# A change to a kernel

A Trainium2 kernel in raw Bass for eight cores. Each change is traced through the code before it is run; then its result is given, and at the end why.

## The inputs

From the reference program:

~~~python
kernel_name = 'mk_decoder_preln_d2_seqx_r2_6e9c13'
~~~

The reference program's inputs, by name, type and shape, before any split over the cores:

~~~text
x: float32 [8, 100, 512]
ctx_768: float32 [8, 722, 384]
L0_attn_time_decay: float32 [512]
L0_attn_time_first: float32 [512]
L0_attn_w_tk: float32 [512, 512]
L0_attn_w_tv: float32 [512, 512]
L0_attn_w_tr: float32 [512, 512]
L0_attn_w_ck: float32 [512, 2048]
L0_attn_w_cv: float32 [2048, 512]
L0_attn_w_cr: float32 [512, 512]
L0_attn_ln1_g: float32 [512]
L0_attn_ln1_b: float32 [512]
L0_attn_ln2_g: float32 [512]
L0_attn_ln2_b: float32 [512]
L0_attn_mix_k: float32 [1, 1, 512]
L0_attn_mix_v: float32 [1, 1, 512]
L0_attn_mix_r: float32 [1, 1, 512]
L0_attn_cmix_k: float32 [1, 1, 512]
L0_attn_cmix_r: float32 [1, 1, 512]
L0_xattn_Wq: float32 [512, 512]
L0_xattn_bq: float32 [512]
L0_xattn_Wk: float32 [384, 512]
L0_xattn_bk: float32 [512]
L0_xattn_Wv: float32 [384, 512]
L0_xattn_bv: float32 [512]
L0_xattn_Wo: float32 [512, 512]
L0_xattn_bo: float32 [512]
L0_ffn_centroids: float32 [8, 512]
L0_ffn_W1: float32 [8, 512, 2048]
L0_ffn_b1: float32 [8, 2048]
L0_ffn_W2: float32 [8, 2048, 512]
L0_ffn_b2: float32 [8, 512]
L1_attn_weight_q: float32 [512, 512]
L1_attn_weight_k: float32 [512, 512]
L1_attn_weight_v: float32 [512, 512]
L1_attn_theta: float32 [512]
L1_xattn_Wq: float32 [512, 1024]
L1_xattn_Wk: float32 [384, 1024]
L1_xattn_Wv: float32 [384, 1024]
L1_xattn_Wo: float32 [1024, 512]
L1_xattn_bo: float32 [512]
L1_ffn_qweights: int32 [6, 512, 512]
L1_ffn_scales: float32 [6, 512, 32]
L1_ffn_biases: float32 [6, 512]
L1_ffn_lora_a: float32 [6, 32, 512]
L1_ffn_lora_b: float32 [6, 512, 32]
L1_ffn_ln_gamma: float32 [3, 512]
L1_ffn_ln_beta: float32 [3, 512]
~~~

## The kernel

This version passes the check below. Parts that the changes do not touch are left out, as marked.

~~~python
from contextlib import ExitStack
import concourse.bass as bass
from concourse import mybir
from concourse.alu_op_type import AluOpType as ALU
F32, F32R, I32 = mybir.dt.float32, mybir.dt.float32r, mybir.dt.int32
ACT = mybir.ActivationFunctionType
AX = mybir.AxisListType
CORES = 8
P = 128
B, S, C = 8, 100, 512
KC = C // P
NKV, CKV = 722, 384
# ... lines 13 to 19 left out
E = 8
NJ = FF // C
LAYERS = 6
GROUP, RANK = 16, 32
EPS, NEG_INF, CLAMP = 1e-5, -1e38, 1e4
RING = 7
PAIRS = 3
PROBS = 6
AHEAD = 3
PARAMS = [("time_decay", KC), ("time_first", KC), ("ln1_g", KC), ("ln1_b", KC), ("ln2_g", KC), ("ln2_b", KC),
# ... lines 30 to 35 left out
    N_PARAMS += _w
def mlp_order(experts):
    n, lag = experts * NJ, 2 if experts == 1 else 3
    order = [(0, s) for s in range(lag)]
    for s in range(n):
        if s + lag < n:
            order.append((0, s + lag))
# ... lines 43 to 51 stand in the diff
    blocks += [("kv", "xWk1"), ("kv", "xWv0"), ("kv", "xWv1")]
    blocks += [("w", "xWq0"), ("w", "xWq1"), ("w", "xWo0"), ("w", "xWo1")]
    for i in range(LAYERS):
        blocks += [("q", i), ("scale", i)]
    return blocks
STREAM = stream()
AT = {b: i for i, b in enumerate(STREAM)}
# ... lines 59 to 64 stand in the diff
    for b, block in enumerate(STREAM):
        if block in last:
            after[b] = AT[last[block]]
            at[b] = at[after[b]]
    return at, after
PLACE, AFTER = places()
class Steps:
    def __init__(self, eng, sem):
        self.eng, self.sem, self.n = eng, sem, 0
# ... lines 74 to 76 left out
    def settle(self):
        self.eng.wait_ge(self.sem, self.n)
class Core:
    def __init__(self, nc, ctx, d):
        self.nc, self.d, self.ctx = nc, d, ctx
        self.sems = {}
        self.ps = ctx.enter_context(nc.psum_tensor("ps", [P, 8, 512], F32))
        sb = lambda n, shape, dt=F32: ctx.enter_context(nc.sbuf_tensor(n, shape, dt))
# ... lines 85 to 104 left out
        (self.ring,), (self.ring_low,) = self.shared([("ring", [P, RING, KC, C], F32)], [("ring_low", [P, RING, KC, C], F32R)])
        self.load = [self.sem(f"block_load{i}") for i in range(RING)]
        self.loads = []
        seen = [0] * RING
        for b, (kind, _) in enumerate(STREAM):
# ... lines 110 to 121 left out
    def sem(self, name):
        if name not in self.sems:
            self.sems[name] = self.ctx.enter_context(self.nc.semaphore(name))
        return self.sems[name]
    def col(self, name, i=0, n=1):
        return self.par[:, COL[name] + i:COL[name] + i + n]
# ... lines 128 to 131 left out
    def load_block(self, sp, b):
        if b >= RING:
            sp.wait_ge(*self.free[AFTER[b]])
        kind, what = STREAM[b]
        sem, d = self.load[PLACE[b]], self.d
        if kind == "w":
            sp.dma_start(self.slot(b), d["w"][d["w_at"][what]].rearrange("p (k n) -> p k n", n=C)).then_inc(sem, 16)
        elif kind == "kv":
            sp.dma_start(self.slot(b)[:, 0:KX], d["kv"][d["kv_at"][what]].rearrange("p (k n) -> p k n", n=C)).then_inc(sem, 16)
        elif kind == "q":
            sp.dma_start(self.slot(b).bitcast(I32), d["qw"][what].rearrange("p (k n) -> p k n", n=C)).then_inc(sem, 16)
        else:
            n = P // GROUP
            for k in range(KC):
                part = d["scales"][what, n * k:n * k + n, :].unsqueeze(1).to_broadcast([n, GROUP, C])
                sp.dma_start(self.slot(b)[:, k], part).then_inc(sem, 16)
def spread(cols, n=S):
    return cols.unsqueeze(2).to_broadcast([cols.shape[0], cols.shape[1], n])
def norm(m, dve, own, src, dst, eps=EPS):
    m.norms += 1
    own(dve.bn_stats(m.stat[:, :], src))
    own.settle()
    own(dve.bn_aggr(m.mv[:, :], m.stat[:, :]))
    own.settle()
    dve.tensor_scalar(m.mv[:, 1:2], m.mv[:, 1:2], eps, None, ALU.add).then_inc(m.sem("norm_var"), 1)
    dve.wait_ge(m.sem("norm_rstd"), m.norms)
    return dve.tensor_scalar(dst, src, m.mv[:, 0:1], m.rstd[:, 0:1], ALU.subtract, ALU.mult)
# ... lines 159 to 164 left out
def to_channels(m, pe, src, bank, chunks=KC):
# ... lines 166 to 168 left out
def turned(m, bank, chunks=KC):
    return m.ps[:, bank, 0:chunks * S].rearrange("p (k s) -> p k s", s=S)
# ... lines 171 to 177 left out
def linear_tokens(m, pe, b, src, bank, start=True, stop=True):
# ... lines 179 to 182 left out
def mix_tokens(m, dve, own, h, step, wanted, done):
    own.settle()
    own(dve.tensor_tensor(step, h[:, :, 1:], h[:, :, 0:S], ALU.subtract))
    own.settle()
    for to, mix in wanted:
        for k in range(KC):
            dve.scalar_tensor_tensor(to[:, k], step[:, k], m.col(mix, k), h[:, k, 0:S], ALU.mult, ALU.add).then_inc(m.sem(done), 1)
class TimeMix:
    def __init__(self, m, sb, mixes, state):
# ... lines 192 to 194 left out
        self.k, self.v, self.r, self.mx, self.qq, self.aa, self.t, self.f, self.top = state
        self.blocks = [AT["w", n] for n in ("w_tk", "w_tv", "w_tr")]
        for i, b in enumerate(self.blocks):
            m.free[b] = (m.sem("tm_mm"), i + 1)
    def tensor(self, pe, beside):
        m = self.m
        pe.wait_ge(m.sem("const_load"), 16)
        keep_warm(m, pe, 7, 8)
        pe.wait_ge(m.sem("tm_norm"), 1)
        to_channels(m, pe, m.xn, 3).then_inc(m.sem("tm_turn"), 1)
        keep_warm(m, pe, 7, 12)
        for i, b in enumerate(self.blocks):
            if i == 2:
                beside()
            pe.wait_ge(m.sem("tm_mixed"), KC * (i + 1))
            linear_channels(m, pe, b, self.a[:, i], i).then_inc(m.sem("tm_mm"), 1)
    def tensor_back(self, pe):
        m = self.m
        pe.wait_ge(m.sem("tm_ry"), 1)
        for k in range(KC):
            last = pe.transpose(m.ps[0:S, 3, k * P:(k + 1) * P], self.a[:, 0, k, :], m.ident[:, :])
        last.then_inc(m.sem("tm_back"), 1)
# ... lines 217 to 222 stand in the diff
        act.activation(self.v[:, :, :], turned(m, 1), ACT.Copy).then_inc(m.sem("tm_v"), 1)
        beside(1)
        act.wait_ge(m.sem("wkv_diff"), 2)
        act.activation(self.qq[:, :, :], self.qq[:, :, :], ACT.Ln).then_inc(m.sem("wkv_exp"), 1)
        beside(2)
        act.wait_ge(m.sem("wkv_diff"), 3)
        act.activation(self.t[:, :, :, :], self.t[:, :, :, :], ACT.Exp).then_inc(m.sem("wkv_exp"), 1)
        act.wait_ge(m.sem("tm_mm"), 3)
        act.activation(self.r[:, :, :], turned(m, 2), ACT.Exp, scale=-1.0).then_inc(m.sem("tm_v"), 1)
        beside(3)
        act.wait_ge(m.sem("wkv_diff"), 4)
        act.activation(self.f[:, :, :, :], self.f[:, :, :, :], ACT.Exp).then_inc(m.sem("wkv_exp"), 1)
        beside(4)
    def vector(self, dve, own):
        m = self.m
        own(dve.memset(self.h[:, :, 0:1], 0.0))
        own(dve.memset(self.mx[:, :, 0:1], NEG_INF))
# ... lines 240 to 243 left out
        own.settle()
        norm(m, dve, own, m.u[:, :], m.xn[:, :]).then_inc(m.sem("tm_norm"), 1)
        dve.wait_ge(m.sem("param_load"), 16)
        dve.wait_ge(m.sem("tm_turn"), 1)
        for k in range(KC):
            own(dve.tensor_scalar(self.h[:, k, 1:], m.ps[:, 3, k * S:(k + 1) * S], m.col("ln1_g", k), m.col("ln1_b", k),
                                  ALU.mult, ALU.add))
        mix_tokens(m, dve, own, self.h, self.b[:, 0], [(self.a[:, i], n) for i, n in enumerate(("mix_k", "mix_v", "mix_r"))],
# ... lines 252 to 263 stand in the diff
        own(dve.tensor_tensor(t[:, 1], k_[:, :, :], top[:, :, :], ALU.subtract))
        own.settle()
        dve.engine_nop().then_inc(m.sem("wkv_diff"), 1)
        dve.wait_ge(m.sem("wkv_exp"), 1)
        for c in range(KC):
            own(dve.tensor_tensor_scan(qq[:, c, 1:], t[:, 0, c, :], t[:, 1, c, :], 1.0, ALU.mult, ALU.add))
        own.settle()
        dve.engine_nop().then_inc(m.sem("wkv_diff"), 1)
        dve.wait_ge(m.sem("wkv_exp"), 2)
        own(dve.tensor_tensor(mx[:, :, :], mx[:, :, :], qq[:, :, :], ALU.add))
        own.settle()
        own(dve.tensor_tensor(top[:, :, :], mx[:, :, 0:S], k_[:, :, :], ALU.max))
        own.settle()
        own(dve.tensor_tensor(t[:, 0], mx[:, :, 0:S], top[:, :, :], ALU.subtract))
# ... lines 278 to 289 stand in the diff
        dve.wait_ge(m.sem("tm_v"), 1)
        own(dve.tensor_tensor(t[:, 1], t[:, 1], self.v[:, :, :], ALU.mult))
        own.settle()
        for c in range(KC):
            own(dve.tensor_tensor_scan(aa[:, c, 1:], t[:, 0, c, :], t[:, 1, c, :], 0.0, ALU.mult, ALU.add))
        dve.wait_ge(m.sem("wkv_exp"), 4)
        dve.wait_ge(m.sem("tm_v"), 2)
        own(dve.tensor_tensor(top[:, :, :], f[:, 0], f[:, 1], ALU.add))
        own.settle()
        own(dve.scalar_tensor_tensor(top[:, :, :], self.r[:, :, :], 1.0, top[:, :, :], ALU.add, ALU.mult))
        own(dve.tensor_tensor(f[:, 0], f[:, 0], aa[:, :, 0:S], ALU.mult))
        own(dve.tensor_tensor(f[:, 1], f[:, 1], self.v[:, :, :], ALU.mult))
        own.settle()
        own(dve.reciprocal(top[:, :, :], top[:, :, :]))
        own(dve.tensor_tensor(f[:, 0], f[:, 0], f[:, 1], ALU.add))
        own.settle()
        dve.wait_ge(m.sem("tm_mm"), 3)
        dve.tensor_tensor(self.a[:, 0], f[:, 0], top[:, :, :], ALU.mult).then_inc(m.sem("tm_ry"), 1)
        dve.wait_ge(m.sem("tm_back"), 1)
        own(dve.tensor_tensor(m.u[:, :], m.ps[0:S, 3, :], m.u[:, :], ALU.add))
        own.settle()
class WideMLP:
    A_BANK, T_BANK, Y_BANK = 0, 2, 4
    def __init__(self, m, name, experts, pairs, bufs, relu, plain=None):
# ... lines 314 to 317 left out
        self.lag = 2 if relu else 3
        self.order = mlp_order(experts)
        self.index = {o: i for i, o in enumerate(self.order)}
        self.raw = [AT["w", (name, second, s)] for second, s in self.order]
        self.hs, self.hb, self.hg, self.hp = bufs
        for i, b in enumerate(self.raw):
            m.free[b] = (self.sem("a_mm"), i + 1) if i < self.whole else self.split(i)
    def sem(self, n):
        return self.m.sem(f"{self.name}_{n}")
    def hidden(self, t):
        return (self.hb if self.relu else self.hg)[:, t % 2]
    def split(self, i, what="low"):
        n, at = divmod(i - self.whole, PAIRS)
        return self.sem(f"w_{what}{at}"), n + 1
    def pair(self, i):
        return self.pairs[:, (i - self.whole) % PAIRS]
    def used(self, i):
        second, s = self.order[i]
        return (self.sem("b_mm") if second else self.sem("a_mm")), s + 1
    def high(self, act, i, part=slice(0, KC)):
# ... lines 338 to 342 left out
        ins = act.activation(self.pair(i)[:, 0, part], m.slot(self.raw[i])[:, part], ACT.Copy)
        if part.stop == KC:
            ins.then_inc(self.split(i, "high")[0], 1)
    def low(self, eng, i):
        m = self.m
        eng.wait_ge(*self.split(i, "high"))
        eng.tensor_tensor(self.pair(i)[:, 1], m.slot(self.raw[i]), self.pair(i)[:, 0].bitcast(F32),
                          ALU.subtract).then_inc(self.split(i)[0], 1)
# ... lines 351 to 362 left out
    def tensor(self, pe, beside):
        m, n = self.m, self.n
        for s in range(-2, n + self.lag - 2):
            if s + 2 < n:
                t = s + 2
                if t >= 2:
                    pe.wait_ge(self.sem("evac"), t - 1)
                self.product(pe, self.A_BANK + t % 2, m.xp, self.index[0, t], True, True).then_inc(self.sem("a_mm"), 1)
            if 0 <= s + 1 < n:
                t = s + 1
                pe.wait_ge(self.sem("evac"), t + 1)
                if t >= 2:
                    pe.wait_ge(self.sem("hb"), t - 1)
                to_channels(m, pe, self.hs[:, t % 2], self.T_BANK + t % 2).then_inc(self.sem("turn"), 1)
            beside(s)
            b = s - self.lag + 2
            if b >= 0:
                e, j = divmod(b, NJ)
                pe.wait_ge(self.sem("h_low"), b + 1)
                if j == 0 and e >= 2:
                    pe.wait_ge(self.sem("y"), e - 1)
                self.product(pe, self.Y_BANK + e % 2, self.hp[:, b % 2], self.index[1, b], j == 0, j == NJ - 1
                             ).then_inc(self.sem("b_mm"), 1)
    def evac(self, act, t):
# ... lines 387 to 390 left out
        act.activation(self.hs[:, t % 2], m.ps[0:S, self.A_BANK + t % 2, :], ACT.Relu if self.relu else ACT.Copy
                       ).then_inc(self.sem("evac"), 1)
    def activate(self, act, t):
# ... lines 394 to 396 left out
        if self.relu:
            act.wait_ge(self.sem("turn"), t + 1)
            act.activation(self.hb[:, t % 2], turned(m, self.T_BANK + t % 2), ACT.Square).then_inc(self.sem("hb"), 1)
# ... lines 400 to 404 left out
    def round(self, act, t):
# ... lines 406 to 408 left out
        if t in self.fast:
            ins = act.activation(self.hp[:, t % 2, 0], self.hidden(t), ACT.Copy)
# ... lines 411 to 413 left out
    def split_vector(self, dve, t):
# ... lines 415 to 417 left out
        dve.tensor_tensor(self.hp[:, t % 2, 1], self.hidden(t), self.hp[:, t % 2, 0].bitcast(F32),
                          ALU.subtract).then_inc(self.sem("h_low"), 1)
    def scalar(self, act):
        n = self.n
        blocks = len(self.order)
        done = PAIRS
        for s in range(-2, n):
            if s >= -1 and s != 1 and done < blocks:
                self.high(act, done)
                done += 1
            if s >= 0 and s not in self.fast:
                self.round(act, s)
            if s + 2 < n:
                self.evac(act, s + 2)
            if s >= 0 and done < blocks:
                self.high(act, done)
                done += 1
            if 0 <= s + 1 < n:
                self.activate(act, s + 1)
    def vector(self, dve, finish, beside):
        m, n = self.m, self.n
        blocks = len(self.order)
        done = PAIRS
        def bias(t):
# ... lines 442 to 444 left out
            dve.tensor_tensor(self.hb[:, t % 2], turned(m, self.T_BANK + t % 2), spread(m.col("b1", t * KC, KC)),
                              ALU.add).then_inc(self.sem("hb"), 1)
# ... lines 447 to 464 left out
    def gpsimd(self, pool, own, beside):
        for t in range(self.n):
# ... lines 467 to 469 left out
            pool.tensor_tensor(self.hp[:, t % 2, 1], self.hg[:, t % 2], self.hp[:, t % 2, 0].bitcast(F32),
                               ALU.subtract).then_inc(self.sem("h_low"), 1)
            beside(t)
def split_tokens_scalar(m, act, src, ready, name):
    act.wait_ge(*ready)
    act.activation(m.xp[:, 0], src, ACT.Copy).then_inc(m.sem(f"{name}_x_high"), 1)
def split_tokens_vector(m, dve, src, name):
    dve.wait_ge(m.sem(f"{name}_x_high"), 1)
    dve.tensor_tensor(m.xp[:, 1], src, m.xp[:, 0].bitcast(F32), ALU.subtract).then_inc(m.sem(f"{name}_x_low"), 1)
class NarrowMLP(WideMLP):
    def scalar(self, act, gate):
        self.high(act, 2)
        self.high(act, 3)
        self.evac(act, 0)
        self.high(act, 4)
        self.evac(act, 1)
        self.activate(act, 0)
        gate()
        self.evac(act, 2)
        self.high(act, 5)
        self.activate(act, 1)
        self.high(act, 6)
        self.evac(act, 3)
        self.activate(act, 2)
        self.high(act, 7)
        self.activate(act, 3)
# ... lines 496 to 508 left out
class ChannelMix:
    GATE_BANK = 5
    def __init__(self, m, sb, tm, mlp):
        self.m, self.mlp = m, mlp
# ... lines 513 to 515 left out
        self.cr = AT["w", "w_cr"]
        m.free[self.cr] = (m.sem("cm_cr"), 1)
    def tensor(self, pe, ahead):
        m = self.m
        pe.wait_ge(m.sem("cm_norm"), 1)
        to_channels(m, pe, m.xn, 3).then_inc(m.sem("cm_turn"), 1)
        ahead(pe)
        def gate(s):
            if s != -1:
                return
            pe.wait_ge(m.sem("cm_mixed"), 2 * KC)
            linear_tokens(m, pe, self.cr, self.a[:, 2], self.GATE_BANK).then_inc(m.sem("cm_cr"), 1)
        pe.wait_ge(m.sem("cm_mixed"), KC)
        self.mlp.tensor(pe, gate)
    def scalar(self, act, ahead):
        m = self.m
        split_tokens_scalar(m, act, self.a[:, 1], (m.sem("cm_mixed"), KC), "L0")
        ahead()
        def gate():
            act.wait_ge(m.sem("cm_cr"), 1)
            act.wait_ge(m.sem("L0_x_low"), 1)
            act.activation(self.gate, m.ps[0:S, self.GATE_BANK, :], ACT.Exp, scale=-1.0).then_inc(m.sem("cm_exp"), 1)
        self.mlp.scalar(act, gate)
# ... lines 539 to 562 left out
class KeysValues:
    def __init__(self, m, name, D, wk, wv, kt, vv, bias, banks, high=None):
        self.banks, self.highs = banks, high
        self.m, self.name, self.D, self.kt, self.vv, self.bias = m, name, D, kt, vv, bias
# ... lines 567 to 578 left out
    def high(self, act, b):
# ... lines 580 to 583 left out
        act.activation(self.highs[:, b % 2], m.slot(self.w[b])[:, 0:KX], ACT.Copy).then_inc(m.sem(f"{self.name}_w_high"), 1)
    def low(self, dve, b):
        m = self.m
        dve.wait_ge(m.sem(f"{self.name}_w_high"), b + 1)
        dve.tensor_tensor(m.ring_low[:, PLACE[self.w[b]], 0:KX], m.slot(self.w[b])[:, 0:KX], self.highs[:, b % 2].bitcast(F32),
                          ALU.subtract).then_inc(m.sem(f"{self.name}_w_low"), 1)
# ... lines 590 to 623 left out
    def scalar(self, act, lo, hi):
        m = self.m
        for g in range(lo, hi):
            what, i, _, j = self.groups[g]
            act.wait_ge(m.sem(f"{self.name}_kv_mm"), g + 1)
            bank = self.banks[g % len(self.banks)]
            if what == "k":
                n, c = divmod(j, KC)
                part = KPARTS[n]
                to, of = self.kt[:, i * KC + c, part], m.ps[:, bank, 0:part.stop - part.start]
                if self.bias:
                    ins = act.activation(to, of, ACT.Identity, bias=m.col("bk", c))
                else:
                    ins = act.activation(to, of, ACT.Copy)
            else:
                if g == self.keys:
                    act.wait_ge(m.sem(f"{self.name}_pad"), 1)
                hs, n = C // self.D, self.rows(j)
                ins = act.activation(self.vv[0:n, j, i * hs:(i + 1) * hs, :],
                                     m.ps[0:n, bank, :].rearrange("p (h d) -> p h d", d=self.D), ACT.Copy)
            ins.then_inc(m.sem(f"{self.name}_kv"), 1)
    def vector_pad(self, dve):
        dve.memset(self.vv[:, KVC - 1], 0.0).then_inc(self.m.sem(f"{self.name}_pad"), 1)
class Attention:
# ... lines 648 to 650 left out
    def __init__(self, m, name, D, kv, clip, pick, bufs):
        self.m, self.name, self.D, self.kv, self.clip, self.pick = m, name, D, kv, clip, pick
# ... lines 653 to 656 left out
    def sem(self, n):
        return self.m.sem(f"{self.name}_{n}")
# ... lines 659 to 680 left out
    def tensor(self, pe, fill):
        m, D = self.m, self.D
        pe.wait_ge(m.sem("probs_pad"), 1)
        def score(p):
# ... lines 685 to 688 left out
            for n, part in enumerate((slice(0, self.width), slice(self.width, NKV))):
                for j in range(2):
                    rows = slice(j * P // 2, (j + 1) * P // 2)
                    last = pe.matmul(self.scores(j)[:, n, 0:part.stop - part.start], self.qh[rows, p, :], self.kv.kt[rows, c, part],
# ... lines 693 to 695 left out
        def turn(p):
            for b, part in enumerate(self.TURNS):
                if p >= 1:
                    pe.wait_ge(*self.copied(p - 1, b))
                for t in range(part.start, part.stop):
# ... lines 701 to 703 left out
                    at = (t - part.start) * S
                    last = pe.transpose(m.ps[:, self.T_BANK + b, at:at + S], self.pr[:, self.slot(p, j), k * P:(k + 1) * P],
                                        m.ident[0:S, 0:S])
                last.then_inc(self.sem("turn"), 1)
        def out(p):
# ... lines 709 to 712 left out
            at, c = (p % 2 * D, p // 2) if self.clip else (0, p % KC)
            for k in range(KVC):
                for j in range(2):
                    r = at + j * P // 2
                    last = pe.matmul(m.ps[r:r + D, self.O_BANK, c * S:(c + 1) * S], self.kv.vv[:, k, self.head(p, j), :],
                                     self.pt[:, j * KVC + k, :], start=k == 0, stop=k == KVC - 1)
            last.then_inc(self.sem("o_mm"), 1)
        def values():
            pe.wait_ge(self.sem("kv"), len(self.kv.groups))
            pe.wait_ge(self.sem("pad"), 1)
# ... lines 723 to 730 stand in the diff
                values()
            if i >= lag + 1:
                out(i - lag - 1)
            if i >= lag:
                turn(i - lag)
        pe.wait_ge(self.sem("rec"), 1)
# ... lines 737 to 749 left out
    def scalar(self, act, extra=None):
        m = self.m
        def evac(p, b):
            to, of = self.turned_bank(act, p, b)
            act.activation(to, of, ACT.Copy).then_inc(self.sem("pt_act"), 1)
        def bounds(p):
            act.wait_ge(self.sem("scores"), 2 * p + 2)
            part = slice(self.slot(p, 0), self.slot(p, 0) + 2)
            act.activation(m.bound[:, part, 0], m.nmax[:, part, 0], ACT.Exp, bias=m.low_clamp[:, :]).then_inc(self.sem("bound"), 1)
        def exp(p, j):
            row = self.probs(p, j)
            if self.clip:
                act.activation(row, row, ACT.Exp, bias=self.nmax(p, j), scale=-1.0).then_inc(self.sem("exp"), 1)
            else:
                act.wait_ge(self.sem("scores"), 2 * p + j + 1)
                act.activation(row, row, ACT.Exp, bias=self.nmax(p, j), scale=-1.0, accum_out=self.sums(p, j)
                               ).then_inc(self.sem("exp"), 1)
        lag = 2 if self.clip else 1
        for i in range(self.N + lag):
            if self.clip:
                if i >= lag:
                    for b in range(3):
                        evac(i - lag, b)
# ... lines 773 to 776 left out
            else:
                if i < self.N:
                    exp(i, 0)
                if i >= lag:
                    evac(i - lag, 0)
                if i < self.N:
                    exp(i, 1)
                if i >= lag:
                    evac(i - lag, 2)
            if extra:
                extra(i)
        for i in range(self.parts):
            act.wait_ge(self.sem("spread_mm"), 1)
            act.activation(self.qh[:, i * KC:(i + 1) * KC], turned(m, self.S_BANK + i), ACT.Copy).then_inc(self.sem("spread"), 1)
    def vector(self, dve, own, extra=None):
# ... lines 792 to 800 left out
        def clip(p, j):
            dve.wait_ge(self.sem("exp"), 2 * p + j + 1)
            row = self.probs(p, j)
            dve.tensor_scalar(row, row, m.bound[:, self.slot(p, j)], None, ALU.max, ALU.add, accum_out=self.sums(p, j)
# ... lines 805 to 811 left out
        for i in range(self.N + 1):
# ... lines 813 to 821 left out
            if not self.clip:
                if i == KC + 1:
                    dve.wait_ge(self.sem("o_mm"), KC)
                    dve.tensor_copy(self.ot[:, 0:KC], turned(m, self.O_BANK)).then_inc(self.sem("half"), 1)
# ... lines 826 to 831 left out
        if not self.clip:
            dve.wait_ge(self.sem("half"), 1)
            dve.wait_ge(self.sem("spread"), 1)
# ... lines 835 to 837 left out
        dve.wait_ge(self.sem("spread"), self.parts)
        ins = dve.tensor_tensor(self.ot[:, part], turned(m, self.O_BANK), self.qh[:, part], ALU.mult)
        if self.clip:
            own(ins)
            own.settle()
            ins = dve.tensor_tensor(self.ot[:, part], self.ot[:, part], spread(m.col("bv", 0, KC)), ALU.add)
        ins.then_inc(self.sem("ot"), 1)
class CrossAttention:
    def __init__(self, m, name, D, wq, wo, kv, biases, pick, bufs):
        self.m, self.name, self.D, self.wq, self.wo, self.biases = m, name, D, wq, wo, biases
        self.core = Attention(m, name, D, kv, biases, pick, bufs)
        self.qh, self.ot = self.core.qh, self.core.ot
        self.q_banks = (7,) if biases else (7, 6)
        self.parts = len(wq)
        for i in range(self.parts):
            m.free[wq[i]] = (self.sem("q_mm"), i + 1)
            m.free[wo[i]] = (self.sem("out_mm"), i + 1)
    def sem(self, n):
        return self.m.sem(f"{self.name}_{n}")
    def tensor(self, pe, fill):
        m = self.m
        pe.wait_ge(self.sem("norm"), 1)
        to_channels(m, pe, m.xn, 3).then_inc(self.sem("x_turn"), 1)
        fill(0)
        pe.wait_ge(self.sem("xt"), 1)
# ... lines 863 to 869 stand in the diff
            linear_tokens(m, pe, b, self.ot[:, i * KC:(i + 1) * KC], 3, i == 0, i == self.parts - 1).then_inc(self.sem("out_mm"), 1)
    def scalar(self, act, fill, extra):
        m = self.m
        act.wait_ge(self.sem("x_turn"), 1)
        act.activation(m.xt[:, :, :], turned(m, 3), ACT.Copy).then_inc(self.sem("xt"), 1)
        fill()
        self.core.scalar(act, extra)
    def vector(self, dve, own, extra=None):
# ... lines 878 to 880 left out
        own(dve.tensor_tensor(m.x[:, :], m.x[:, :], m.bo_row[:, :], ALU.add))
        if self.biases:
            own32 = m.col("own32", 0, 4)
            own(dve.scalar_tensor_tensor(m.own_rows[:, :], own32[:, 0:2], -1.0, own32[:, 2:4], ALU.mult, ALU.subtract))
            own.settle()
        for i in range(self.parts):
            dve.wait_ge(self.sem("q_mm"), i + 1)
            q = turned(m, self.q_banks[i])
            if self.biases:
                own(dve.memset(self.core.spare(), CLAMP))
                for p in range(2 * KC):
                    c, v = divmod(p, 2)
                    dve.tensor_scalar(self.qh[:, p, :], q[:, c, :], m.col("bq", c), m.own_rows[:, v:v + 1], ALU.add, ALU.mult
# ... lines 894 to 896 left out
        self.core.vector(dve, own, extra)
        dve.wait_ge(self.sem("out_mm"), self.parts)
        own(dve.tensor_tensor(m.x[:, :], m.ps[0:S, 3, :], m.x[:, :], ALU.add))
        own.settle()
class Experts:
    def __init__(self, m, sb, mlp):
        self.m, self.mlp = m, mlp
        self.cen = sb("cen", [P, KC, E])
        self.b2 = sb("b2", [E, C])
        self.before = sb("before", [S, E, E])
# ... lines 907 to 910 left out
    def sync(self, sp):
        m = self.m
        sp.dma_start(self.cen[:, :, :], m.d["centroids"]).then_inc(m.sem("gate_load"), 16)
        sp.dma_start(self.b2[:, :], m.d["b2"]).then_inc(m.sem("gate_load"), 16)
        sp.dma_start(self.before[:, :, :], m.d["before"]).then_inc(m.sem("gate_load"), 16)
    def tensor(self, pe):
        m = self.m
        pe.wait_ge(m.sem("moe_norm"), 1)
        to_channels(m, pe, m.xn, 3).then_inc(m.sem("moe_x_turn"), 1)
        keep_warm(m, pe, 7, 5)
        pe.wait_ge(m.sem("moe_xt"), 1)
        pe.wait_ge(m.sem("gate_load"), 48)
        for k in range(KC):
            last = pe.matmul(m.ps[0:S, 7, 0:E], m.xt[:, k, :], self.cen[:, k, :], start=k == 0, stop=k == KC - 1)
        last.then_inc(m.sem("gate_mm"), 1)
        pe.wait_ge(m.sem("moe_x_low"), 1)
        def biases(s):
            if s == 2:
                pe.wait_ge(m.sem("gates"), 1)
                pe.transpose(m.ps[0:E, 7, 0:S], self.rank[:, :], m.ident[0:S, 0:S]).then_inc(m.sem("gate_mm"), 1)
            elif s == 4:
                pe.wait_ge(m.sem("gate_t"), 1)
                pe.matmul(m.ps[0:S, 6, :], self.gt[:, :], self.b2[:, :], start=True, stop=True).then_inc(m.sem("gate_mm"), 1)
        self.mlp.tensor(pe, biases)
    def scalar(self, act):
        m = self.m
        split_tokens_scalar(m, act, turned(m, 3), (m.sem("moe_x_turn"), 1), "moe")
        act.activation(m.xt[:, :, :], turned(m, 3), ACT.Copy).then_inc(m.sem("moe_xt"), 1)
        act.wait_ge(m.sem("gate_mm"), 1)
        act.activation(self.sc[:, :], m.ps[0:S, 7, 0:E], ACT.Exp, scale=-1.0).then_inc(m.sem("gate_exp"), 1)
        act.wait_ge(m.sem("a_exp"), H)
        act.activation(m.nmax[:, 0], m.low_clamp[:, :], ACT.Gelu)
        self.mlp.scalar(act)
    def gpsimd(self, pool, own, beside):
        self.mlp.gpsimd(pool, own, beside)
    def gpsimd_ahead(self, pool):
        for i in range(PAIRS):
            self.mlp.low(pool, i)
    def vector(self, dve, own, at_end):
# ... lines 950 to 952 left out
        split_tokens_vector(m, dve, m.xt[:, :, :], "moe")
        sc, rank = self.sc, self.rank
        def step(ins):
            own(ins)
            own.settle()
        dve.wait_ge(m.sem("gate_load"), 48)
        dve.wait_ge(m.sem("gate_exp"), 1)
        step(dve.tensor_scalar(sc[:, :], sc[:, :], 1.0, None, ALU.add))
        step(dve.reciprocal(sc[:, :], sc[:, :]))
        mine = sc[:, :].unsqueeze(2).to_broadcast([S, E, E])
        other = sc[:, :].unsqueeze(1).to_broadcast([S, E, E])
# ... lines 964 to 966 left out
        step(dve.tensor_tensor(self.cmp[:, :, :], self.cmp[:, :, :], self.eq[:, :, :], ALU.add))
        step(dve.tensor_reduce(rank[:, :], self.cmp[:, :, :], AX.X, ALU.add))
        step(dve.tensor_scalar(rank[:, :], rank[:, :], 1.5, None, ALU.is_lt))
        step(dve.tensor_tensor(rank[:, :], rank[:, :], sc[:, :], ALU.mult))
        step(dve.tensor_reduce(self.den[:, :], rank[:, :], AX.X, ALU.add))
        step(dve.reciprocal(self.den[:, :], self.den[:, :]))
        dve.tensor_scalar(rank[:, :], rank[:, :], self.den[:, 0:1], None, ALU.mult).then_inc(m.sem("gates"), 1)
        def biases(s):
# ... lines 975 to 977 left out
            elif s == 4:
                dve.wait_ge(m.sem("gate_mm"), 3)
                step(dve.tensor_tensor(m.x[:, :], m.ps[0:S, 6, :], m.x[:, :], ALU.add))
        def finish(e):
# ... lines 982 to 986 left out
            dve.scalar_tensor_tensor(m.x[:, :], m.ps[0:S, WideMLP.Y_BANK + e % 2, :], rank[:, e:e + 1], m.x[:, :],
                                     ALU.mult, ALU.add).then_inc(m.sem("moe_y"), 1)
        self.mlp.vector(dve, finish, biases)
        dve.wait_ge(m.sem("moe_y"), E)
class Retention:
    def __init__(self, m, sb, q, k):
# ... lines 993 to 996 left out
        self.blocks = [AT["w", n] for n in ("rq", "rk", "rv")]
        for i, b in enumerate(self.blocks):
            m.free[b] = (m.sem("ret_mm"), i + 1)
    def sync(self, sp):
        sp.dma_start(self.decay[:, :], self.m.d["decay"]).then_inc(self.m.sem("decay_load"), 16)
    def tensor(self, pe, between):
        m = self.m
        between(pe, 0)
        pe.wait_ge(m.sem("ret_norm"), 1)
        to_channels(m, pe, m.xn, 3).then_inc(m.sem("ret_turn"), 1)
        between(pe, 1)
        pe.wait_ge(m.sem("ret_xt"), 1)
        for i, b in enumerate(self.blocks[0:2]):
            linear_channels(m, pe, b, m.xt, i).then_inc(m.sem("ret_mm"), 1)
        linear_tokens(m, pe, self.blocks[2], m.xt, 2).then_inc(m.sem("ret_mm"), 1)
        between(pe, 2)
        pe.wait_ge(m.sem("ret_qk"), 2)
        for k in range(KC):
            last = pe.matmul(m.ps[0:S, 3, 0:S], self.k[:, k, :], self.q[:, k, :], start=k == 0, stop=k == KC - 1)
        last.then_inc(m.sem("ret_s_mm"), 1)
        between(pe, 3)
        pe.wait_ge(m.sem("ret_s"), 1)
        pe.wait_ge(m.sem("ret_v"), 1)
        pe.matmul(m.ps[0:S, 0, :], self.st[:, :], m.o[:, 0:C], start=True, stop=True).then_inc(m.sem("ret_o_mm"), 1)
        between(pe, 4)
    def scalar(self, act, between):
        m = self.m
        act.activation(self.theta[:, :], m.col("theta", 0, KC), ACT.Exp, scale=0.0).then_inc(m.sem("ret_theta"), 1)
        between(0)
        act.wait_ge(m.sem("ret_turn"), 1)
        act.activation(m.xt[:, :, :], turned(m, 3), ACT.Copy).then_inc(m.sem("ret_xt"), 1)
        between(1)
        act.wait_ge(m.sem("ret_mm"), 3)
        act.activation(m.o[:, 0:C], m.ps[0:S, 2, :], ACT.Copy).then_inc(m.sem("ret_v"), 1)
    def vector(self, dve, own, after_norm):
# ... lines 1032 to 1035 left out
        for i, to in enumerate((self.q, self.k)):
            dve.wait_ge(m.sem("ret_mm"), i + 1)
            dve.tensor_tensor(to[:, :, :], turned(m, i), spread(self.theta[:, :]), ALU.mult).then_inc(m.sem("ret_qk"), 1)
# ... lines 1039 to 1044 left out
class Quantised:
    HALF = 7.5
    Y_BANK, Z_BANK, T_BANK, WARM_BANK = 0, 2, 3, 7
    def __init__(self, m, la, lb, z):
        self.m, self.la, self.lb, self.z = m, la, lb, z
        self.q = [AT["q", i] for i in range(LAYERS)]
        self.s = [AT["scale", i] for i in range(LAYERS)]
# ... lines 1052 to 1054 left out
    def sync(self, sp):
        m = self.m
        sp.wait_ge(m.sem("a_out_mm"), 1)
        sp.wait_ge(m.sem("moe_b_mm"), E * NJ)
        sp.dma_start(self.la[:, :, :, :], m.d["lora_a"]).then_inc(m.sem("lora_load"), 16)
        sp.dma_start(self.lb[:, :, :], m.d["lora_b"]).then_inc(m.sem("lora_load"), 16)
    def weight(self, dve, i, part=slice(0, KC)):
# ... lines 1062 to 1066 left out
        ins = dve.scalar_tensor_tensor(q, q.bitcast(I32), 7.5, m.slot(self.s[i])[:, part], ALU.subtract, ALU.mult)
        if part.stop == KC:
            ins.then_inc(m.sem("f_weight"), 1)
    def tensor(self, pe):
        m = self.m
        pe.wait_ge(m.sem("lora_load"), 32)
        for i in range(LAYERS):
            even, bank = i % 2 == 0, self.Y_BANK + i % 2
            if even:
                if i > 0:
                    keep_warm(m, pe, self.WARM_BANK, 3)
                pe.wait_ge(m.sem("f_h"), i // 2 + 1)
                to_channels(m, pe, m.xn if i == 0 else m.u, self.T_BANK).then_inc(m.sem("f_turn"), 1)
                keep_warm(m, pe, self.WARM_BANK, 3)
                pe.wait_ge(m.sem("f_xt"), i // 2 + 1)
            else:
                keep_warm(m, pe, self.WARM_BANK, 10)
                pe.wait_ge(m.sem("f_norm"), i // 2 + 1)
                to_channels(m, pe, m.xn, self.T_BANK).then_inc(m.sem("f_turn"), 1)
                keep_warm(m, pe, self.WARM_BANK, 2)
            pe.wait_ge(m.sem("f_weight"), i + 1)
            for k in range(KC):
                if not even:
                    pe.wait_ge(m.sem("f_gelu"), KC * (i // 2) + k + 1)
                if k == KC - 1:
                    for j in range(KC):
                        last = pe.matmul(m.ps[0:RANK, self.Z_BANK, 0:S], self.la[:, i, j, :], m.xt[:, j, :], start=j == 0,
                                         stop=j == KC - 1)
                    last.then_inc(m.sem("f_z_mm"), 1)
                pe.matmul(m.ps[0:S, bank, :], m.xt[:, k, :], m.slot(self.q[i])[:, k, :], start=k == 0, stop=False)
            pe.wait_ge(m.sem("f_z"), i + 1)
            pe.wait_ge(m.sem("f_lora"), 2)
            pe.matmul(m.ps[0:S, bank, :], self.z[:, :], self.lb[:, i, :], start=False, stop=True).then_inc(m.sem("f_mm"), 1)
    def scalar(self, act):
        m = self.m
        for i in range(LAYERS):
            act.wait_ge(m.sem("f_turn"), i + 1)
            if i % 2 == 0:
                act.activation(m.xt[:, :, :], turned(m, self.T_BANK), ACT.Copy).then_inc(m.sem("f_xt"), 1)
            else:
                for k in range(KC):
                    g = (i // 2) * KC + k
                    act.activation(m.xt[:, k, :], m.ps[:, self.T_BANK, k * S:(k + 1) * S], ACT.Gelu, scale=m.col("gamma", g),
                                   bias=m.col("beta", g)).then_inc(m.sem("f_gelu"), 1)
            act.wait_ge(m.sem("f_z_mm"), i + 1)
            act.activation(self.z[0:RANK, :], m.ps[0:RANK, self.Z_BANK, 0:S], ACT.Copy).then_inc(m.sem("f_z"), 1)
    def vector(self, dve, own):
# ... lines 1114 to 1120 left out
        own.settle()
        for i in range(LAYERS):
# ... lines 1123 to 1126 left out
            if i % 2 == 0:
                norm(m, dve, own, bank, m.xn[:, :], EPS * self.HALF ** 2).then_inc(m.sem("f_norm"), 1)
                if i == LAYERS - 2:
                    own(dve.tensor_tensor(m.x[:, :], m.x[:, :], m.u[:, :], ALU.add))
                    own.settle()
            elif i < LAYERS - 1:
                dve.scalar_tensor_tensor(m.u[:, :], bank, 1 / self.HALF, m.u[:, :], ALU.mult, ALU.add).then_inc(m.sem("f_h"), 1)
                dve.wait_ge(m.sem("f_h"), i // 2 + 2)
            else:
                dve.scalar_tensor_tensor(m.x[:, :], bank, 1 / self.HALF, m.x[:, :], ALU.mult, ALU.add).then_inc(m.sem("f_out"), 1)
def build(nc, d):
    with ExitStack() as ctx:
# ... lines 1139 to 1144 left out
        scans = [(n, [P, KC, S], F32) for n in ("tm_k", "tm_v", "tm_r")]
# ... lines 1146 to 1160 left out
        cmix = ChannelMix(m, sb, tm, NarrowMLP(m, "L0", 1, pairs, hidden, True, mixes[0][:, 1]))
        kv0 = KeysValues(m, "a", 32, [AT["kv", "Wk"]], [AT["kv", "Wv"]], kt0, vv0, True, (6, 5, 7))
        x0 = CrossAttention(m, "a", 32, [AT["w", "Wq"]], [AT["w", "Wo"]], kv0, True, pick,
                            (pr0, pt0, ot0, qh0))
        moe = Experts(m, sb, WideMLP(m, "moe", E, pairs, hidden, False))
        ret = Retention(m, sb, ret_q, ret_k)
        kv1 = KeysValues(m, "b", 64, [AT["kv", f"xWk{i}"] for i in range(2)], [AT["kv", f"xWv{i}"] for i in range(2)], kt1, vv1, False, (6, 7, 4, 5), kv_high)
        x1 = CrossAttention(m, "b", 64, [AT["w", f"xWq{i}"] for i in range(2)], [AT["w", f"xWo{i}"] for i in range(2)], kv1, False, pick,
# ... lines 1169 to 1171 left out
        N0, N1 = len(kv0.groups), len(kv1.groups)
        CUTS = (0, 3, 4, 6, 8, N1 - 4)
        def heads_load(sp, i):
            sp.dma_start(m.bo_row[:, :], d["bo"][i:i + 1].to_broadcast([S, C])).then_inc(m.sem(f"bo_load{i}"), 16)
            sp.dma_start(pick[:, 0:(i + 1) * KC], d[f"pick{i}"]).then_inc(m.sem(f"pick_load{i}"), 16)
        with nc.Block() as block:
            @block.sync
            def _(sp):
                sp.dma_start(m.x[:, :], d["x"]).then_inc(m.sem("x_load"), 16)
                sp.dma_start(m.ident[:, :], d["ident"]).then_inc(m.sem("const_load"), 16)
                sp.dma_start(m.par[:, :], d["params"]).then_inc(m.sem("param_load"), 16)
                m.load_block(sp, AT["w", "w_tk"])
                m.load_block(sp, AT["w", "w_tv"])
                sp.dma_start(m.ctx_t[:, :, KPARTS[0]], d["ctx"][:, :, KPARTS[0]]).then_inc(m.sem("ctx_load0"), 16)
# ... lines 1186 to 1199 stand in the diff
                        ffn.sync(sp)
                sp.wait_ge(m.sem("f_out"), 1)
                sp.dma_start(d["out"], m.x[:, :]).then_inc(m.sem("store"), 16)
                sp.wait_ge(m.sem("store"), 16)
# ... lines 1204 to 1215 stand in the diff
                ret.tensor(pe, lambda pe, i: kv1.tensor(pe, CUTS[i], CUTS[i + 1]))
                x1.tensor(pe, lambda i: kv1.tensor(pe, *((N1 - 4, N1 - 2), (N1 - 2, N1))[i]))
                keep_warm(m, pe, ffn.WARM_BANK, 12)
                ffn.tensor(pe)
            @block.scalar
            def _(act):
                def beside_scans(i):
# ... lines 1223 to 1237 stand in the diff
                act.wait_ge(m.sem("moe_hg"), E * NJ)
                kv1.high(act, 0)
                act.wait_ge(m.sem("moe_h_low"), E * NJ)
                act.wait_ge(m.sem("moe_b_mm"), E * NJ - 1)
                kv1.high(act, 1)
                ret.scalar(act, lambda i: kv1.scalar(act, CUTS[i], CUTS[i + 1]))
                kv1.scalar(act, CUTS[2], kv1.done[0])
# ... lines 1245 to 1251 left out
            def _(pool):
# ... lines 1253 to 1261 left out
                moe.gpsimd_ahead(pool)
                inverse_deviation(m, pool, 5)
                def split_context(t):
# ... lines 1265 to 1267 left out
                    if low:
                        own.settle()
                        pool.tensor_tensor(m.ctx_low[:, k], m.ctx_t[:, k], m.ctx_high[:, k].bitcast(F32), ALU.subtract
# ... lines 1271 to 1274 left out
                moe.gpsimd(pool, own, split_context)
# ... lines 1276 to 1278 left out
            def _(dve):
                own = Steps(dve, m.sem("dve_own"))
                dve.memset(m.low_clamp[:, :], -CLAMP).then_inc(m.sem("low_clamp"), 1)
                kv0.vector_pad(dve)
                tm.vector(dve, own)
                cmix.vector(dve, own)
                x0.vector(dve, own)
                moe.vector(dve, own, lambda: kv1.low(dve, 0))
                ret.vector(dve, own, lambda: kv1.low(dve, 1))
# ... lines 1288 to 1300 left out
def kernel(**inputs):
# ... lines 1302 to 1309 left out
    L0, X0, F0, R1, X1, F1 = "L0_attn_", "L0_xattn_", "L0_ffn_", "L1_attn_", "L1_xattn_", "L1_ffn_"
    par = {n: a[L0 + n] for n in ("time_decay", "time_first", "ln1_g", "ln1_b", "ln2_g", "ln2_b",
# ... lines 1312 to 1315 left out
    named = {n: a[L0 + n] for n in ("w_tk", "w_tv", "w_tr", "w_cr")} | {n: a[X0 + n] for n in ("Wq", "Wk", "Wv", "Wo")}
    named |= {"rq": a[R1 + "weight_q"], "rk": a[R1 + "weight_k"], "rv": a[R1 + "weight_v"]}
    for i in range(2):
        part = slice(i * C, (i + 1) * C)
        named |= {f"x{n}{i}": a[X1 + n][:, part] for n in ("Wq", "Wk", "Wv")} | {f"xWo{i}": a[X1 + "Wo"][part]}
    def block(what):
        if isinstance(what, str):
            return tile(named[what])
        name, second, s = what
        e, j = divmod(s, NJ)
        part = slice(j * C, (j + 1) * C)
        first, last = (a[L0 + "w_ck"], a[L0 + "w_cv"]) if name == "L0" else (a[F0 + "W1"][e], a[F0 + "W2"][e])
        return tile(last[part] if second else first[:, part])
    d, arrays = {}, {}
    for kind in ("w", "kv"):
        names = [what for k, what in STREAM if k == kind]
        d[f"{kind}_at"] = {what: i for i, what in enumerate(names)}
# ... lines 1333 to 1351 left out
    own = [{"x": np.ascontiguousarray(a["x"][c]),
            "ctx": np.ascontiguousarray(a["ctx_768"][c].reshape(NKV, KX, P).transpose(2, 1, 0))} for c in range(CORES)]
# ... lines 1354 to 1361 left out
~~~

## The check

Each version is built for the chip and then run in the instruction-level simulator with its race detector on. The run must end, and the outputs must be finite and agree with the reference within bounds. A version can fail by a data race, a semaphore race, a deadlock, NaN or inf, wrong values, a read of memory that it has not written, or a refusal by the build. The simulator fills memory that was never written with NaN and refuses most reads of bytes that still belong to an earlier tile.

## Change 1, to the kernel above

~~~diff
--- before.py
+++ after.py
@@ -43,9 +43,9 @@
         order.append((1, s))
     return order
 def stream():
-    blocks = [("w", n) for n in ("w_tk", "w_tv", "w_tr")] + [("kv", "Wk")]
+    blocks = [("w", n) for n in ("w_tk", "w_tv", "w_tr")] + [("kv", "Wk"), ("kv", "Wv")]
     mlp = [("w", ("L0", second, s)) for second, s in mlp_order(1)]
-    blocks += mlp[:2] + [("w", "w_cr"), mlp[2], ("kv", "Wv")] + mlp[3:]
+    blocks += mlp[:2] + [("w", "w_cr")] + mlp[2:]
     blocks += [("w", "Wq"), ("w", "Wo")]
     blocks += [("w", ("moe", second, s)) for second, s in mlp_order(E)]
     blocks += [("kv", "xWk0"), ("w", "rq"), ("w", "rk"), ("w", "rv")]
@@ -59,6 +59,15 @@
 def places():
     at = [b % RING for b in range(len(STREAM))]
     after = [b - RING for b in range(len(STREAM))]
+    mlp = [AT["w", ("L0", second, s)] for second, s in mlp_order(1)]
+    cr, wq, wo = (AT["w", n] for n in ("w_cr", "Wq", "Wo"))
+    owners = [AT["w", "w_tk"], AT["w", "w_tv"], AT["w", "w_tr"], AT["kv", "Wk"], mlp[0], mlp[1], cr, mlp[2], mlp[3], mlp[4],
+              mlp[5], mlp[6], AT["kv", "Wv"], mlp[7], wq, wo]
+    for b, owner in enumerate(owners, RING):
+        after[b] = owner
+        at[b] = at[owner]
+    for b in range(RING + len(owners), len(STREAM)):
+        at[b] = at[after[b]]
     last = {("scale", 1): ("w", "xWq0"), ("q", 2): ("w", "xWq1"), ("scale", 2): ("scale", 0), ("q", 3): ("scale", 1),
             ("scale", 3): ("scale", 2), ("q", 4): ("w", "xWo0"), ("scale", 4): ("w", "xWo1"), ("q", 5): ("scale", 3),
             ("scale", 5): ("q", 0)}
@@ -217,6 +226,11 @@
     def scalar(self, act, beside):
         m = self.m
         beside(0)
+        act.wait_ge(m.sem("tm_mm"), 1)
+        act.activation(self.k[:, :, :], turned(m, 0), ACT.Copy).then_inc(m.sem("tm_k"), 1)
+        for c in range(KC):
+            act.activation(self.a[:, 0, c], m.ps[:, 0, c * S:(c + 1) * S], ACT.Identity, bias=m.col("time_first", c)
+                           ).then_inc(m.sem("tm_first"), 1)
         act.wait_ge(m.sem("wkv_diff"), 1)
         act.activation(self.t[:, :, :, :], self.t[:, :, :, :], ACT.Exp).then_inc(m.sem("wkv_exp"), 1)
         act.wait_ge(m.sem("tm_mm"), 2)
@@ -252,12 +266,11 @@
                    "tm_mixed")
         k_, t, f, mx, qq, aa, top = self.k, self.t, self.f, self.mx, self.qq, self.aa, self.top
         dve.wait_ge(m.sem("tm_mm"), 1)
-        own(dve.tensor_copy(k_[:, :, :], turned(m, 0)))
-        own.settle()
         for c in range(KC):
-            own(dve.tensor_tensor_scan(mx[:, c, 1:], k_[:, c, :], m.col("time_decay", c).to_broadcast([P, S]), NEG_INF,
+            own(dve.tensor_tensor_scan(mx[:, c, 1:], m.ps[:, 0, c * S:(c + 1) * S], m.col("time_decay", c).to_broadcast([P, S]), NEG_INF,
                                        ALU.max, ALU.add))
         own.settle()
+        dve.wait_ge(m.sem("tm_k"), 1)
         own(dve.tensor_tensor(top[:, :, :], mx[:, :, 0:S], k_[:, :, :], ALU.max))
         own.settle()
         own(dve.tensor_tensor(t[:, 0], mx[:, :, 0:S], top[:, :, :], ALU.subtract))
@@ -278,12 +291,11 @@
         own(dve.tensor_tensor(t[:, 1], k_[:, :, :], top[:, :, :], ALU.subtract))
         own.settle()
         dve.engine_nop().then_inc(m.sem("wkv_diff"), 1)
-        own(dve.tensor_tensor(k_[:, :, :], k_[:, :, :], spread(m.col("time_first", 0, KC)), ALU.add))
-        own.settle()
-        own(dve.tensor_tensor(top[:, :, :], mx[:, :, 0:S], k_[:, :, :], ALU.max))
+        dve.wait_ge(m.sem("tm_first"), KC)
+        own(dve.tensor_tensor(top[:, :, :], mx[:, :, 0:S], self.a[:, 0], ALU.max))
         own.settle()
         own(dve.tensor_tensor(f[:, 0], mx[:, :, 0:S], top[:, :, :], ALU.subtract))
-        own(dve.tensor_tensor(f[:, 1], k_[:, :, :], top[:, :, :], ALU.subtract))
+        own(dve.tensor_tensor(f[:, 1], self.a[:, 0], top[:, :, :], ALU.subtract))
         own.settle()
         dve.engine_nop().then_inc(m.sem("wkv_diff"), 1)
         dve.wait_ge(m.sem("wkv_exp"), 3)
@@ -723,8 +735,8 @@
         pe.wait_ge(self.sem("kv"), self.kv.keys)
         lag = 2 if self.clip else 1
         for i in range(self.N + lag):
-            if i == 1:
-                fill()
+            if 1 <= i <= lag:
+                fill(i)
             if i < self.N:
                 score(i)
             if i == lag:
@@ -863,7 +875,7 @@
         for i, b in enumerate(self.wq):
             pe.wait_ge(self.sem("kv"), self.core.kv.last_use(self.q_banks[i]))
             linear_channels(m, pe, b, m.xt, self.q_banks[i]).then_inc(self.sem("q_mm"), 1)
-        self.core.tensor(pe, lambda: fill(1))
+        self.core.tensor(pe, fill)
         keep_warm(m, pe, Attention.S_BANK + 2, 6)
         for i, b in enumerate(self.wo):
             pe.wait_ge(self.sem("ot"), i + 1)
@@ -1186,14 +1198,15 @@
                 m.load_block(sp, AT["kv", "Wk"])
                 m.load_block(sp, AT["w", "w_tr"])
                 sp.dma_start(m.ctx_t[:, :, KPARTS[1]], d["ctx"][:, :, KPARTS[1]]).then_inc(m.sem("ctx_load1"), 16)
-                for b in range(AT["kv", "Wk"] + 1, RING):
+                for b in range(AT["kv", "Wv"], RING):
                     m.load_block(sp, b)
-                heads_load(sp, 0)
-                moe.sync(sp)
-                ret.sync(sp)
                 after = AT["kv", "xWv1"]
                 for b in range(RING, len(STREAM)):
                     m.load_block(sp, b)
+                    if b == AT["w", "w_cr"] + 2:
+                        heads_load(sp, 0)
+                        moe.sync(sp)
+                        ret.sync(sp)
                     if b == after:
                         sp.wait_ge(m.sem("a_out_mm"), 1)
                         heads_load(sp, 1)
@@ -1204,12 +1217,12 @@
             @block.tensor
             def _(pe):
                 tm.tensor(pe, lambda: kv0.tensor(pe, 0, 2))
-                kv0.tensor(pe, 2, 8)
+                kv0.tensor(pe, 2, 6)
                 tm.tensor_back(pe)
-                kv0.tensor(pe, 8, 9)
-                cmix.tensor(pe, lambda pe: kv0.tensor(pe, 9, 11))
-                kv0.tensor(pe, 11, N0 - 1)
-                x0.tensor(pe, lambda i: kv0.tensor(pe, *((N0 - 1, N0 - 1), (N0 - 1, N0))[i]))
+                kv0.tensor(pe, 6, 8)
+                cmix.tensor(pe, lambda pe: kv0.tensor(pe, 8, 9))
+                kv0.tensor(pe, 9, N0 - 2)
+                x0.tensor(pe, lambda i: kv0.tensor(pe, *((N0 - 2, N0 - 2), (N0 - 2, N0 - 1), (N0 - 1, N0))[i]))
                 keep_warm(m, pe, 7, 12)
                 moe.tensor(pe)
                 pe.wait_ge(m.sem("moe_y"), E - 1)
@@ -1223,15 +1236,15 @@
                     if i == 2:
                         kv0.scalar(act, 0, 2)
                     if i == 4:
-                        kv0.scalar(act, 2, 9)
+                        kv0.scalar(act, 2, 8)
                 def beside_heads(i):
-                    if i == 0:
-                        kv0.scalar(act, N0 - 1, N0)
+                    if i < 2:
+                        kv0.scalar(act, N0 - 2 + i, N0 - 1 + i)
                     if 2 <= i < 2 + 2 * PAIRS:
                         moe.mlp.high(act, i // 2 - 1, HALVES[i % 2])
                 tm.scalar(act, beside_scans)
-                cmix.scalar(act, lambda: kv0.scalar(act, 9, 11))
-                kv0.scalar(act, 11, N0 - 1)
+                cmix.scalar(act, lambda: kv0.scalar(act, 8, 9))
+                kv0.scalar(act, 9, N0 - 2)
                 x0.scalar(act, lambda: None, beside_heads)
                 moe.scalar(act)
                 act.wait_ge(m.sem("moe_turn"), E * NJ)
~~~

### Trace

1. The diff, hunk by hunk.
   - `stream`: ("kv","Wv") moves to index 4, so blocks shift.
   - `places`: an `owners` list sets `AFTER` and `PLACE` for 16 blocks from index 7; later blocks follow `after`.
   - `TimeMix.scalar`: ScalarE copies bank 0 to `self.k` (`tm_k`), then writes `self.a[:, 0]` from bank 0 with bias `time_first` (`tm_first`, KC increments).
   - `TimeMix.vector`: the SBUF copy of k goes; the scans read PSUM bank 0; waits on `tm_k` and `tm_first` are added; `self.a[:, 0]` replaces the shifted k.
   - `Attention.tensor`, `CrossAttention.tensor`: `fill(i)` for 1 <= i <= lag.
   - Sync: `heads_load(0)`, `moe.sync` and `ret.sync` move after block `w_cr`+2.
   - Tensor and scalar queues: new cuts of the kv0 groups.

2. Stream indices. `high` in `NarrowMLP` runs to 7, so the narrow MLP has 8 blocks and NJ = 4. Indices: w_tk 0, w_tv 1, w_tr 2, Wk 3, Wv 4, mlp0 5, mlp1 6, w_cr 7, mlp2..mlp7 8..13, Wq 14, Wo 15, expert blocks from 16. The weight and kv array indices are built from `STREAM` itself, so they follow the move.

3. Does any slot get two owners? For b = 7..22 the owners are 0,1,2,3,5,6,7,8,9,10,11,12,4,13,14,15: each of 0..15 once. Slots are 0,1,2,3,5,6,0,1,2,3,5,6,4,0,1,2. Block 23 takes `after` 16, slot 3, and so on, one successor each. The `last` table then rewrites the tail in order. The map is consistent. Lines 110 to 121, which turn it into load counts, are left out; the visible loop enumerates the stream.

4. Can the sync queue stall? Block 19 waits for Wv, whose last group now runs inside x0. By then blocks 14 and 15 (Wq, Wo) and 16 to 18 have been issued, and x0 plus `moe.mlp.high` of 0, 1, 2 need no more. Block 10 waits for Wk, whose 8 key groups are done before `cmix.tensor`. Block 9 waits for w_tr, freed by `tm_mm` 3; the moved small loads follow it and serve x0 and later stages. No cycle appears.

5. kv0 groups. There are 8 keys and 6 value groups, N0 = 14. Tensor cuts: 0-2, 2-6, 6-8, 8-9, 9-12, 12-13, 13-14. Scalar cuts: 0-2, 2-8, 8-9, 9-12, 12-13, 13-14. Both cover all groups in the same order. Groups 6 and 7 come after `tensor_back`, which waits `tm_ry`; that needs `wkv_exp` 4, raised before `beside(4)` drains groups 2-8. That closes the suspected deadlock.

6. Banks of those groups, from (6, 5, 7). Group 7 uses bank 5 and is drained in `beside_scans(4)`. The gate product in bank 5 follows a wait on `evac` 1, later in ScalarE's FIFO. Group 10 writes bank 5 after the gate; the tensor queue has by then passed waits on later `evac` values, and ScalarE reads the gate before `evac(2)`. Group 11 in bank 7 stays the last user of 7, which `last_use` covers.

7. Fills in x0. With lag = 2, `fill(1)` runs group 12 in bank 6 and `fill(2)` group 13 in bank 5. ScalarE drains them in `extra(0)` and `extra(1)`. At i = 2, `values()` waits for all `kv` increments before `turn(0)`. Does `extra(1)` wait on something that waits on it? It needs `kv_mm` 14, issued after `score(1)` and before `score(2)`; nothing printed makes score 1 need `extra(1)`. For x1 lag is 1, so only `fill(1)` is called, and its tuple has two entries. The constants defining attention's own banks are left out.

8. `self.a[:, 0]` as a new buffer for the shifted k. Its former reader is the first `linear_channels`; ScalarE writes after `tm_mm` >= 1, so the weight product has finished. The vector queue reads it after `tm_first` >= KC = 4 and later overwrites it with `tm_ry` data after `own.settle()`. `m.col("time_first", c)` reads parameters; `tm_mm` 1 follows `tm_mixed`, which VectorE raises after `param_load` 16. These orders hold.

9. `self.k`: written on ScalarE, then `tm_k`; VectorE waits `tm_k` 1 before the `max`. Its read-only uses follow. The value loses nothing: `f[:, 1]` takes `self.a[:, 0]`, equal to k plus time_first.

10. Bank 0 while this goes on. ScalarE: `act.wait_ge(m.sem("tm_mm"), 1)` then `act.activation(self.k[:, :, :], turned(m, 0), ACT.Copy)`, followed by four `Identity` reads of columns c*100..c*100+100 of bank 0. VectorE: `dve.wait_ge(m.sem("tm_mm"), 1)` then four scans whose input is `m.ps[:, 0, c * S:(c + 1) * S]`. Both queues are released by one increment of `tm_mm`.

11. Does anything separate the two streams? `dve.wait_ge(m.sem("tm_k"), 1)` stands after the scans and their settle, so it orders later work only. The `tm_first` wait comes later still. On ScalarE the next wait is `wkv_diff` 1, after all five reads. `beside(0)` may delay ScalarE, but it precedes the `tm_mm` wait and creates no ordering with the scans. The copy reads 400 columns on 128 partitions; the first scan reads columns 0..99 of the same bank and all four quadrants. Nothing orders them.

12. Is a read against a read harmless? The Trainium skill's PSUM page says two engines on one bank and quadrant at once raise `PSUM_COLLISION`, ScalarE read with VectorE read included, and that colliding readers mostly get wrong data. The removed code had VectorE alone copy bank 0 and scan from SBUF. The passing parts also keep engines apart: the expert token split on VectorE reads `m.xt` rather than bank 3, which ScalarE reads.

13. Can the two miss each other in time? Both wait on the same event, so overlap is the normal case unless ScalarE is held in `beside(0)`. Either way the pair is unordered. One uncertainty remains: how strictly the race detector treats two reads of one bank.

14. Weighing. Ring map, group cuts, fills and the reuse of `self.a[:, 0]` close. The one fault left is bank 0, read by ScalarE and VectorE after the same `tm_mm` increment with no semaphore between. It comes in the first stage, before any other candidate. The forecast is a PSUM bank conflict, with a pass possible if read pairs are not counted.

Verdict before the run: it fails with a data race (chance of passing: 36 in 100).

### Result

The version failed with a data race.

~~~text
PsumBankConflict: PSUM bank conflict (core 0): Activation READ(ps) and the earlier DVE READ(ps) both use PSUM bank 0, partitions 0-31, and nothing orders them: the earlier instruction is DVE instruction #35 and engine Activation is only synchronized with DVE instructions through #23.
Prior Instruction I-3988 : DVE TensorScalarPtr out=[dt.float32@wkv_m_set+304:[[404, 128], [1, 100]]] in=[dt.float32@ps_set+300:[[4096, 128], [1, 100]], -100000000000000000000000000000000000000, dt.float32@par_set+3:[[218, 128], [0, 100]]] op0=AluOpType.max reverse0=False op1=AluOpType.add reverse1=False apply_transpose=False is_tensor_scalar_addr=False is_scalar_tensor_tensor=True is_tensor_tensor_scan=True negate_second_output=False  update:S[dve_own]++1
Current Instruction I-2995 : ACT Activation wait:S[tm_mm]>=1 out=[dt.float32@tm_k_set:[[400, 128], [1, 400]]] in=[dt.float32@ps_set:[[4096, 128], [1, 400]], 0, 1, 0] func=ActivationFunctionType.Copy  update:S[tm_k]++1
~~~

## Trying a fix

Steps 10 and 11 found it: Activation I-2995, released by `tm_mm`, and DVE I-3988 (#35, the scan at column 300) both read bank 0, ordered only through #23. The scans must wait for all five ScalarE reads; `tm_k` covers only the copy, `tm_first` at KC covers all.

~~~diff
--- before.py
+++ after.py
@@ -267,4 +267,5 @@
         k_, t, f, mx, qq, aa, top = self.k, self.t, self.f, self.mx, self.qq, self.aa, self.top
         dve.wait_ge(m.sem("tm_mm"), 1)
+        dve.wait_ge(m.sem("tm_first"), KC)
         for c in range(KC):
             own(dve.tensor_tensor_scan(mx[:, c, 1:], m.ps[:, 0, c * S:(c + 1) * S], m.col("time_decay", c).to_broadcast([P, S]), NEG_INF,
~~~

The fourth `Identity` raises `tm_first` to KC after the copy and the other reads, so every ScalarE read of bank 0 precedes the scans. ScalarE waits there only for `tm_mm` 1, and the printed `beside_scans(0)` does nothing, so no cycle arises. No semaphore or buffer is added. The remaining risk is a second fault in the new ring map or the regrouped kv0 work, partly resting on left-out lines. Chance of passing: 82 in 100.

The patched version passed the check.

The pass confirms that with `tm_first` at KC before the scans, nothing unordered is left that the detector reports; the patched version was not run on a chip. The patch cures the fault. The try's "must wait" is too strong: holding ScalarE's five reads until the scans have finished would also have ordered the two engines on bank 0. The chosen order gives up the overlap of the scans with ScalarE's five reads, so the scans no longer follow `tm_mm` directly. The later waits on `tm_k` and `tm_first` in `TimeMix.vector` are now redundant. The ring and group hunks were tested only together.

## Why change 1 failed

The deciding rule, from the message and the Trainium skill's PSUM page, is that two engines must not use one bank and quadrant with nothing ordering them, reads against reads included. Before the change VectorE alone copied bank 0 to SBUF and scanned that copy, so no second engine read the bank.

On a chip. A chip would be harmed if the accesses overlap: the PSUM page measured a ScalarE read with a VectorE read raising the collision error on 20 of 20 executes, with colliding readers mostly getting wrong data. This kernel on a chip: not run.

The trace in hindsight. Steps 10 to 12 decided it.

Step 11 is false in "`beside(0)` may delay ScalarE", and step 13 in "unless ScalarE is held in `beside(0)`": `beside_scans` acts only for `i == 2` and `i == 4`, so call 0 does nothing. The ring and group numbers recount correctly: 16 owners, slot list, 14 groups and their cuts.

The result settles step 13's doubt about read pairs, since the detector reports them. The patched version passing shows that the check found nothing in the ring, group and fill changes. Steps 3 and 7 rested partly on left-out lines.

To carry over. When a change moves a PSUM read to another engine or drops an SBUF copy, list every engine reading that bank and check that a semaphore orders each pair, because reads by two different engines on one bank and quadrant at once also collide.
